# A change to a kernel

A Trainium2 kernel in raw Bass. Each change is traced through the code before it is run; then its result is given, and at the end why.

## The inputs

From the reference program:

~~~python
kernel_name = 'mk_xattn_ffn_d2_seqx_r4_5bd88a'
~~~

The reference program's inputs, by name, type and shape:

~~~text
x: float32 [4, 1024, 256]
ctx_768: float32 [4, 64, 192]
L0_xattn_w_q: float32 [256, 1024]
L0_xattn_w_kv: float32 [192, 2048]
L0_xattn_w_out: float32 [1024, 256]
L0_xattn_b_out: float32 [256]
L0_ffn_w_gate: float32 [768, 256]
L0_ffn_w_up: float32 [768, 256]
L0_ffn_w_down: float32 [256, 768]
L1_xattn_Wq: float32 [256, 1024]
L1_xattn_Wk: float32 [192, 1024]
L1_xattn_Wv: float32 [192, 1024]
L1_xattn_Wo: float32 [1024, 256]
L1_xattn_bo: float32 [256]
L1_xattn_q_down: float32 [256, 32]
L1_xattn_q_up: float32 [32, 1024]
L1_xattn_q_alpha: float32 [1]
L1_xattn_k_down: float32 [192, 32]
L1_xattn_k_up: float32 [32, 1024]
L1_xattn_k_alpha: float32 [1]
L1_xattn_v_down: float32 [192, 32]
L1_xattn_v_up: float32 [32, 1024]
L1_xattn_v_alpha: float32 [1]
L1_xattn_o_down: float32 [1024, 32]
L1_xattn_o_up: float32 [32, 256]
L1_xattn_o_alpha: float32 [1]
L1_xattn_Wk_ipa: float32 [192, 1024]
L1_xattn_Wv_ipa: float32 [192, 1024]
L1_ffn_Wr: float32 [256, 8]
L1_ffn_br: float32 [8]
L1_ffn_W1: float32 [8, 256, 1024]
L1_ffn_b1: float32 [8, 1024]
L1_ffn_W2: float32 [8, 1024, 256]
L1_ffn_b2: float32 [8, 256]
~~~

## The kernel

This version passes the check below. Parts that the changes do not touch are left out, as marked.

~~~python
from contextlib import ExitStack
import concourse.bass as bass
from concourse import mybir
F32 = mybir.dt.float32
I16 = mybir.dt.int16
I32 = mybir.dt.int32
U16 = mybir.dt.uint16
U32 = mybir.dt.uint32
F16 = mybir.dt.float16
ALU = mybir.AluOpType
ACT = mybir.ActivationFunctionType
AX = mybir.AxisListType
RMAX = bass.bass_isa.ReduceOp.max
P = 128
B, S, D = 4, 1024, 256
T = B * S
NT = T // P
DT = D // P
KV, C = 64, 192
C1 = C - P
H, HD = 16, 64
INNER = H * HD
NP = INNER // P
IPA = 4
RANK = 32
FF, QB = 768, 32
FT = FF // P
CH = 512
NC = T // CH
E, HID = 8, 1024
HT = HID // P
WN = D * HID // P
TR = 2 * P
CAP = T + TR
ROW = D + 2
NTL = (2 * T + E * (TR - 1)) // TR
EPS = 1e-5
EXPONENT = 0x7F800000
XN_SCALE = 1024.0
P_SCALE = 32768.0
MAGIC = 12582912.0
QACT = 32767.0
class Scope:
    taken = []
    def __init__(self, nc, tag):
        self.nc, self.tag, self.ctx = nc, tag, ExitStack()
    def __enter__(self):
        self.ctx.__enter__()
        return self
    def __exit__(self, *a):
        return self.ctx.__exit__(*a)
    def sb(self, name, shape, dt=F32):
        return self.ctx.enter_context(self.nc.sbuf_tensor(f"{self.tag}_{name}", shape, dt))
    def ps(self, name, shape, dt=F32):
        return self.ctx.enter_context(self.nc.psum_tensor(f"{self.tag}_{name}", shape, dt))
    def sem(self, name):
        sem = self.ctx.enter_context(self.nc.semaphore(f"{self.tag}_{name}"))
        self.taken.append(sem)
        return sem
    def block(self):
        return self.ctx.enter_context(self.nc.Block())
# ... lines 62 to 64 left out
        def _(sp):
            for sem in sems:
                sp.sem_clear(sem)
    sems.clear()
def need(eng, sem, n):
    if not (isinstance(n, int) and n <= 0):
        eng.wait_ge(sem, n)
# ... lines 72 to 79 left out
def there(t, n):
    return not isinstance(t, int) or 0 <= t < n
# ... lines 82 to 89 left out
        def _(sp):
            sp.dma_start(crow[:, :, :], ctx_in.rearrange("(r b) k c -> (b k) r c", r=2)).then_inc(cin, 16)
        @block.gpsimd
        def _(pool):
            nc.gpsimd.memset(ident[:, :], 0.0).then_inc(idz, 1)
            pool.wait_ge(idz, 1)
            nc.gpsimd.affine_select(out=ident[:, :], in_=ident[:, :], compare_op=ALU.not_equal, fill=1.0,
                                    base=0, pattern=[[-1, P]], channel_multiplier=1).then_inc(idr, 1)
        @block.tensor
        def _(pe):
            pe.wait_ge(idr, 1)
            pe.wait_ge(cin, 16)
            for r in range(2):
                nc.tensor.transpose(pT[:, 2 * r, :], crow[:, r, 0:P], ident[:, :])
                last = nc.tensor.transpose(pT[0:C1, 2 * r + 1, :], crow[:, r, P:C], ident[:, :])
            last.then_inc(ctx_t, 1)
        @block.vector
        def _(dve):
            dve.wait_ge(ctx_t, 1)
            for r in range(2):
                nc.vector.tensor_copy(ctxT[:, 0, r * P:(r + 1) * P], pT[:, 2 * r, :])
                nc.vector.tensor_copy(ctxT[0:C1, 1, r * P:(r + 1) * P], pT[0:C1, 2 * r + 1, :])
def prepare_attention(nc, tag, w, ctxT, ident, M, VW, unscale, x=None, x_res=None, stats=None, x_in=()):
    lora = "q_down" in w
    RING = 6
    with Scope(nc, tag) as s:
# ... lines 116 to 134 left out
        am, gm = s.sb("am", [P, 4]), s.sb("gm", [P, 4])
        bound, scale = s.sb("bound", [P, 2]), s.sb("scale", [P, 2])
        block = s.block()
        first, second = [], []
# ... lines 139 to 157 left out
        def _(sp):
            for loads, sem in ((first, early), (second, late)):
                if lora and loads is second:
                    sp.dma_start(up[:, :], w["q_up"]).then_inc(up_in, 16)
                for dst, src in loads:
                    sp.dma_start(dst, src).then_inc(sem, 16)
            for g, sem in enumerate(x_in):
                per = NT // (2 * B)
                sp.dma_start(x_res[:, per * g:per * g + per, :],
                             x.rearrange("b (p t) d -> p b t d", p=P)[:, g // 2, per * (g % 2):per * (g % 2 + 1), :]
                             ).then_inc(sem, 16)
            if lora:
                for n, key in enumerate(("k_up", "v_up")):
                    sp.wait_ge(used, n + 1)
                    sp.dma_start(up[:, :], w[key]).then_inc(up_in, 16)
        @block.gpsimd
        def _(pool):
            nc.gpsimd.memset(Kd[:, :, :, :], 0.0).then_inc(zero, 1)
            nc.gpsimd.memset(Vd[:, :, :, :], 0.0).then_inc(zero, 1)
            pool.wait_ge(am_r, 1)
            nc.gpsimd.partition_all_reduce(gm[:, :], am[:, :], P, RMAX).then_inc(gm_r, 1)
# ... lines 179 to 256 left out
        def _(dve):
# ... lines 258 to 321 left out
            then(nc.vector.tensor_scalar(bound[:, :].bitcast(I32), bound[:, :].bitcast(I32), EXPONENT, None, ALU.bitwise_and))
            then(nc.vector.reciprocal(scale[:, :], bound[:, :]))
            then(nc.vector.tensor_scalar(scale[:, :], scale[:, :], 16384.0, None, ALU.mult))
            nc.vector.tensor_scalar(unscale[:, 0:1], bound[:, 0:1], 2.0 ** -14 / XN_SCALE, None, ALU.mult)
            nc.vector.tensor_scalar(unscale[:, 1:2], bound[:, 1:2], 2.0 ** -14 / P_SCALE, None, ALU.mult)
            then(nc.vector.tensor_scalar(scale[:, 0:1], scale[:, 0:1], HD ** -0.5, None, ALU.mult))
            dve.sem_inc(sc_r, 1)
            m = 0
            for hi, lo, col in results:
# ... lines 331 to 333 left out
                nc.vector.scalar_tensor_tensor(out=lo, in0=ring[:, b, :].rearrange("p (b n) -> p b n", b=hi.shape[1]),
                                               scalar=scale[:, col:col + 1], in1=hi,
                                               op0=ALU.mult, op1=ALU.subtract).then_inc(moved, 1)
                if x_in:
# ... lines 338 to 343 left out
        def _(act):
            act.wait_ge(sc_r, 1)
            for m, (hi, lo, col) in enumerate(results):
                act.wait_ge(made, steps_before + m + 1)
                b = (steps_before + m) % RING
                nc.scalar.activation(hi, ring[:, b, :].rearrange("p (b n) -> p b n", b=hi.shape[1]), ACT.Copy,
                                     scale=scale[:, col:col + 1]).then_inc(hi_r, 1)
def rstd_of(nc, tag, stats, mv, rstd, nmr=None):
    with Scope(nc, tag) as s:
# ... lines 353 to 356 left out
        def _(dve):
            for t in range(NT):
                last = nc.vector.bn_aggr(mv[:, t, :], stats[:, t, :])
            last.then_inc(m, 1)
            dve.wait_ge(m, 1)
            nc.vector.tensor_scalar(ve[:, :], mv[:, :, 1], EPS, None, ALU.add).then_inc(a, 1)
            dve.wait_ge(b, 1)
            nc.vector.reciprocal(rstd[:, :], sd[:, :]).then_inc(c, 1)
            if nmr is not None:
                dve.wait_ge(c, 1)
                nc.vector.scalar_tensor_tensor(out=nmr[:, :], in0=mv[:, :, 0], scalar=-1.0, in1=rstd[:, :],
                                               op0=ALU.mult, op1=ALU.mult)
        @block.scalar
        def _(act):
            act.wait_ge(a, 1)
            nc.scalar.activation(sd[:, :], ve[:, :], ACT.Sqrt).then_inc(b, 1)
# ... lines 373 to 380 left out
def attention(nc, tag, groups, bias_in, x_res, mv, rstd, nmr, stats, ident, M, VW, unscale, experts_w=None, ssq=None):
    assert NT == 4 * E
    NG = len(groups)
    NS = 4
    with Scope(nc, tag) as s:
# ... lines 386 to 406 left out
        def tile(buf, t):
            return buf[:, bass.ds(t, 1), :].rearrange("p o d -> p (o d)")
        def turned(ps):
            return ps[:, 0:D].rearrange("p (d n) -> p d n", d=DT)
        @block.sync
        def _(sp):
            sp.dma_start(bias[:, :], bias_in.unsqueeze(0).to_broadcast([P, D])).then_inc(bias_s, 16)
            def load_half(m, e, j):
                src = experts_w[m]
                rows = src.shape[1] // 2
                sp.dma_start(half[j][:, :].rearrange("p (t n) -> p t n", n=src.shape[2]),
                             src[bass.ds(e, 1), j * rows:(j + 1) * rows, :].rearrange("o (t p) n -> p (o t) n", p=P)
                             ).then_inc(half_in[j], 16)
            if experts_w:
                for j in range(2):
                    load_half(0, 0, j)
                for m in range(2):
                    with nc.sync.Fori(1 - m, E, 1) as e:
                        for j in range(2):
                            sp.wait_ge(ssq_r, 2 * (m * E + e) + j - 1)
                            load_half(m, e, j)
# ... lines 428 to 479 left out
        def _(act):
            def norm(t, j):
                need(act, xT_r, t - 1)
                nc.scalar.activation(xn[:, j, :], tile(x_res, t), ACT.Identity, bias=nmr[:, bass.ds(t, 1)],
                                     scale=rstd[:, bass.ds(t, 1)]).then_inc(xn_r, 1)
            def high_x(t, j):
                act.wait_ge(xT_r, t + 1)
                need(act, sc_r, t - 1)
                nc.scalar.mul(xnT_hi[j][:, :, :], turned(ps_xT), XN_SCALE).then_inc(xhi_r, 1)
            def take_scores(t, j):
                act.wait_ge(sc_r, t + 1)
                need(act, pT_r, 2 * (t - 3))
                nc.scalar.copy(sc[j][:, :, :], ps_s[j % 2][:, :].rearrange("p (h k) -> p h k", h=H)).then_inc(ev_r, 1)
            def high_p(t, j):
                need(act, y_r, t - 1)
                for g in range(2):
                    act.wait_ge(pT_r, 2 * t + g + 1)
                    nc.scalar.mul(pT_hi[j][:, 4 * g:4 * g + 4, :], ps_p[:, 4 * g:4 * g + 4, :], P_SCALE).then_inc(phi_r, 1)
            def exps(t, j):
                act.wait_ge(sub_r, t + 1)
                nc.scalar.activation(sc[j][:, :, :], sc[j][:, :, :], ACT.Exp, scale=unscale[:, 0:1]).then_inc(exp_r, 1)
            def squares(t, j):
                act.wait_ge(half_in[j], 16 * (t // 2 + 1))
                act.sem_inc(arrived, 1)
                nc.scalar.activation(half[j][:, :], half[j][:, :], ACT.Square, accum_out=ssq[:, bass.ds(t, 1)]
                                     ).then_inc(ssq_r, 1)
            def step(k, j):
                if there(k + 4, NT):
                    norm(k + 4, j % 2)
                if there(k + 3, NT):
                    take_scores(k + 3, (j + 3) % NS)
                if there(k + 4, NT):
                    high_x(k + 4, j % 2)
                if there(k, NT):
                    high_p(k, j % 2)
                if there(k + 2, NT):
                    exps(k + 2, (j + 2) % NS)
                if experts_w and there(k, NT):
                    squares(k, j % 2)
            in_steps_by(nc.scalar, NT, 4, 0, NS, step)
# ... lines 520 to 541 left out
            def inverses(t, j):
                dve.wait_ge(sum_r, t + 1)
                nc.vector.reciprocal(ri[:, j, :, :], sm[:, j, :, :]).then_inc(ri_r, 1)
# ... lines 545 to 549 left out
            def statistics(t):
                dve.wait_ge(res_r, t + 1)
                nc.vector.bn_stats(tile(stats, t), tile(x_res, t))
# ... lines 553 to 555 left out
                if there(k + 1, NT):
                    sums(k + 1, (j + 1) % NS)
                if there(k - 2, NT):
                    statistics(k - 2)
                if there(k + 1, NT):
                    inverses(k + 1, (j + 1) % NS)
                if there(k + 3, NT):
                    maxima(k + 3, (j + 3) % NS)
                if there(k + 4, NT):
                    rest_x(k + 4, j % 2)
                if there(k, NT):
                    rest_p(k, j % 2)
            in_steps_by(nc.vector, NT, 4, 2, NS, step)
        @block.gpsimd
        def _(pool):
            def against(t, j, what, op, sem):
                for g, (lo, hi) in enumerate(groups):
                    part = sc[j][:, :, lo:hi]
                    last = nc.gpsimd.tensor_tensor(part, part, what[:, j, :, g].unsqueeze(2).to_broadcast([P, H, hi - lo]), op)
                last.then_inc(sem, 1)
            def subtract(t, j):
                pool.wait_ge(mx_r, t + 1)
                against(t, j, mx, ALU.subtract, sub_r)
            def normalise(t, j):
                pool.wait_ge(ri_r, t + 1)
                against(t, j, ri, ALU.mult, prob_r)
            def add_bias(t):
                pool.wait_ge(xn_r, t + 1)
                nc.gpsimd.tensor_tensor(tile(x_res, t), tile(x_res, t), bias[:, :], ALU.add).then_inc(xb_r, 1)
            def step(k, j):
                if there(k + 1, NT):
                    normalise(k + 1, (j + 1) % NS)
                if there(k + 3, NT):
                    subtract(k + 3, (j + 3) % NS)
                if there(k + 4, NT):
                    add_bias(k + 4)
            pool.wait_ge(bias_s, 16)
            in_steps_by(nc.gpsimd, NT, 4, 0, NS, step)
def quantise_weights(nc, w_gate, w_up, w_down, WgT, WuT, WdT, un, ident):
    NB = FF * D // (P * QB)
    with Scope(nc, "qw") as s:
        w = [s.sb(f"w{i}", [P, NB, QB]) for i in range(3)]
        am, sc, rs = s.sb("am", [P, NB]), s.sb("sc", [P, NB]), s.sb("rs", [P, NB])
        top, gtop, up = s.sb("top", [P, 3]), s.sb("gtop", [P, 3]), s.sb("up", [P, 3])
        ring = s.ps("ring", [P, 4, CH])
        loaded = [s.sem(f"loaded{i}") for i in range(3)]
        c, ready, made, moved, high, top_r, gtop_r, up_r = (
            s.sem(n) for n in ("c", "ready", "made", "moved", "high", "top_r", "gtop_r", "up_r"))
        block = s.block()
        def parts(m):
            i, g = divmod(m, 3)
            if i < 2:
                return i, [x[:, :, 2 * g * P:(2 * g + 2) * P] for x in (WgT, WuT)[i]]
            return i, [x[:, 2 * g:2 * g + 2, :] for x in WdT]
        def banked(m):
            return ring[:, m % 4, :].rearrange("p (d n) -> p d n", d=2)
        @block.sync
        def _(sp):
            for i, src in enumerate((w_gate, w_up, w_down)):
                sp.dma_start(w[i][:, :, :].rearrange("p (o b) q -> p o (b q)", o=src.shape[0] // P),
                             src.rearrange("(o p) i -> p o i", p=P)).then_inc(loaded[i], 16)
        @block.vector
        def _(dve):
            n = [0]
            def then(ins):
                n[0] += 1
                ins.then_inc(c, 1)
                dve.wait_ge(c, n[0])
            for i in range(3):
                dve.wait_ge(loaded[i], 16)
                wi, per = w[i][:, :, :], [P, NB, QB]
                then(nc.vector.tensor_reduce(am[:, :], wi, AX.X, ALU.max, apply_absolute_value=True))
                nc.vector.tensor_reduce(top[:, i:i + 1], am[:, :], AX.X, ALU.max).then_inc(top_r, 1)
                then(nc.vector.tensor_scalar(sc[:, :], am[:, :], 1.0 / 7.0, 1e-12, ALU.mult, ALU.max))
                then(nc.vector.reciprocal(rs[:, :], sc[:, :]))
                then(nc.vector.tensor_tensor(wi, wi, rs[:, :].unsqueeze(2).to_broadcast(per), ALU.mult))
                then(nc.vector.tensor_scalar(wi, wi, MAGIC, MAGIC, ALU.add, ALU.subtract))
                then(nc.vector.tensor_scalar(wi, wi, 7.0, -8.0, ALU.min, ALU.max))
                nc.vector.tensor_tensor(wi, wi, sc[:, :].unsqueeze(2).to_broadcast(per), ALU.mult).then_inc(ready, 1)
            dve.wait_ge(gtop_r, 1)
            then(nc.vector.tensor_scalar(gtop[:, :], gtop[:, :], 1e-20, None, ALU.max))
            then(nc.vector.tensor_scalar(gtop[:, :].bitcast(I32), gtop[:, :].bitcast(I32), EXPONENT, None, ALU.bitwise_and))
            nc.vector.tensor_scalar(un[:, :], gtop[:, :], 2.0 ** -14, None, ALU.mult)
            then(nc.vector.reciprocal(up[:, :], gtop[:, :]))
            then(nc.vector.tensor_scalar(up[:, :], up[:, :], 2.0 ** 14, None, ALU.mult))
            dve.sem_inc(up_r, 1)
            for m in range(9):
                i, (hi, lo) = parts(m)
                dve.wait_ge(high, m + 1)
                nc.vector.scalar_tensor_tensor(out=lo, in0=banked(m), scalar=up[:, i:i + 1], in1=hi,
                                               op0=ALU.mult, op1=ALU.subtract).then_inc(moved, 1)
        @block.scalar
        def _(act):
            act.wait_ge(up_r, 1)
            for m in range(9):
                i, (hi, lo) = parts(m)
                act.wait_ge(made, m + 1)
                nc.scalar.activation(hi, banked(m), ACT.Copy, scale=up[:, i:i + 1]).then_inc(high, 1)
        @block.gpsimd
        def _(pool):
            pool.wait_ge(top_r, 3)
            nc.gpsimd.partition_all_reduce(gtop[:, :], top[:, :], P, RMAX).then_inc(gtop_r, 1)
        @block.tensor
        def _(pe):
            m = 0
            for i in range(3):
                pe.wait_ge(ready, i + 1)
                src = w[i][:, :, :].rearrange("p (o b) q -> p o (b q)", o=DT if i == 2 else FT)
                for g in range(3):
                    if m >= 4:
                        pe.wait_ge(moved, m - 3)
                    for a in range(2):
                        for b in range(2):
                            if i < 2:
                                blk = src[:, 2 * g + b, a * P:(a + 1) * P]
                            else:
                                blk = src[:, b, (2 * g + a) * P:(2 * g + a + 1) * P]
                            last = nc.tensor.transpose(ring[:, m % 4, (2 * a + b) * P:(2 * a + b + 1) * P], blk, ident[:, :])
                    last.then_inc(made, 1)
                    m += 1
def quantise_input(nc, x_res, rstd, nmr, scale_x, inv, xT, ident):
    TC = CH // P
    with Scope(nc, "qx") as s:
        xn = [s.sb(f"xn{j}", [P, TC, D]) for j in range(2)]
        am, top, gm = s.sb("am", [P, NC]), s.sb("top", [P, 1]), s.sb("gm", [P, 1])
        ps = [s.ps(f"ps{j}", [P, DT, CH]) for j in range(2)]
        c, xn_r, am_r, top_r, gm_r, t_r, e_r = (
            s.sem(n) for n in ("c", "xn_r", "am_r", "top_r", "gm_r", "t_r", "e_r"))
        block = s.block()
        @block.scalar
        def _(act):
            for g in range(NC):
                need(act, t_r, g - 1)
                need(act, am_r, g - 1)
                for i in range(TC):
                    t = TC * g + i
                    last = nc.scalar.activation(xn[g % 2][:, i, :], x_res[:, t, :], ACT.Identity,
                                                bias=nmr[:, t:t + 1], scale=rstd[:, t:t + 1])
                last.then_inc(xn_r, 1)
        @block.tensor
        def _(pe):
            for g in range(NC):
                pe.wait_ge(xn_r, g + 1)
                need(pe, e_r, g - 1)
                for d in range(DT):
                    for i in range(TC):
                        last = nc.tensor.transpose(ps[g % 2][:, d, i * P:(i + 1) * P],
                                                   xn[g % 2][:, i, d * P:(d + 1) * P], ident[:, :])
                last.then_inc(t_r, 1)
        @block.vector
        def _(dve):
            def largest(g):
                dve.wait_ge(xn_r, g + 1)
                nc.vector.tensor_reduce(am[:, g:g + 1], xn[g % 2][:, :, :], AX.XY, ALU.max,
                                        apply_absolute_value=True).then_inc(am_r, 1)
            def keep(g):
                dve.wait_ge(t_r, g + 1)
                nc.vector.tensor_copy(xT[:, :, g * CH:(g + 1) * CH], ps[g % 2][:, :, :]).then_inc(e_r, 1)
            largest(0)
            for g in range(1, NC):
                largest(g)
                keep(g - 1)
            dve.wait_ge(am_r, NC)
            nc.vector.tensor_reduce(top[:, :], am[:, :], AX.X, ALU.max).then_inc(top_r, 1)
            keep(NC - 1)
            dve.wait_ge(gm_r, 1)
            nc.vector.tensor_scalar(scale_x[:, :], gm[:, :], 1.0 / QACT, 1e-12, ALU.mult, ALU.max).then_inc(c, 1)
            dve.wait_ge(c, 1)
            nc.vector.reciprocal(inv[:, :], scale_x[:, :])
        @block.gpsimd
        def _(pool):
            pool.wait_ge(top_r, 1)
            nc.gpsimd.partition_all_reduce(gm[:, :], top[:, :], P, RMAX).then_inc(gm_r, 1)
def gated_mlp(nc, x_res, stats, scale_x, inv, xT, xq, WgT, WuT, WdT, un, up_dram, gate):
    HF = FT // 2
    U = HF * CH
    NU = 2 * NC
    with Scope(nc, "gm") as s:
        gmax, umax, pmax = s.sb("gmax", [P, NU]), s.sb("umax", [P, NU]), s.sb("pmax", [P, NU])
        red = s.sb("red", [P, 3])
        allr = s.sb("allr", [P, 3])
        sc = s.sb("sc", [P, 10])
        SG, SU, SP, IU, IP, IG = range(6)
        CG, CU = 8, 9
        stg = [s.sb(f"stg{j}", [P, U]) for j in range(2)]
        gq = [s.sb(f"gq{j}", [P, U], I16) for j in range(2)]
        sq = [s.sb(f"sq{j}", [P, U], U16) for j in range(2)]
        ps = s.ps("bank", [P, FT, CH])
        def unit(u):
            return gate[:, u * U:(u + 1) * U]
        def banks(h):
            return ps[:, h * HF:(h + 1) * HF, :]
        def three(x):
            return x.rearrange("p (o n) -> p o n", o=HF)
        with Scope(nc, "gu") as z:
            lv = [x[:, 0:DT * CH].rearrange("p (d n) -> p d n", d=DT) for x in gq]
            lv_r, xhi_r, xlo_r = z.sem("lv_r"), z.sem("xhi_r"), z.sem("xlo_r")
            g_mm, g_ev, gm_s, c, cg_r = z.sem("g_mm"), z.sem("g_ev"), z.sem("gm_s"), z.sem("c"), z.sem("cg_r")
            u_mm, u_ev, u_red = z.sem("u_mm"), z.sem("u_ev"), z.sem("u_red")
            u_st = [z.sem(f"u_st{h}") for h in range(2)]
            gq_r, sig_r, sq_r, pr_r = z.sem("gq_r"), z.sem("sig_r"), z.sem("sq_r"), z.sem("pr_r")
            gred, gall, sg_r, pm_s = z.sem("gred"), z.sem("gall"), z.sem("sg_r"), z.sem("pm_s")
            block = z.block()
            def chunk(x, n):
                return x[:, :, n * CH:(n + 1) * CH]
            @block.tensor
            def _(pe):
                def half(w, h, c0, mm):
                    for o in range(h * HF, h * HF + HF):
                        n = 0
                        for d in range(DT):
                            for a, b in ((w[0], xq[0]), (w[1], xq[0]), (w[0], xq[1])):
                                last = nc.tensor.matmul(ps[:, o, :], a[:, d, o * P:(o + 1) * P], b[:, d, bass.ds(c0, CH)],
                                                        start=(n == 0), stop=(n == 3 * DT - 1))
                                n += 1
                    last.then_inc(mm, 1)
                pe.wait_ge(xlo_r, 1)
                for h in range(2):
                    half(WgT, h, 0, g_mm)
                with nc.tensor.Fori(1, NC, 1) as k:
                    pe.wait_ge(xlo_r, k + 1)
                    for h in range(2):
                        pe.wait_ge(g_ev, 2 * k + h - 1)
                        half(WgT, h, k * CH, g_mm)
                for h in range(2):
                    pe.wait_ge(g_ev, 2 * NC + h - 1)
                    half(WuT, h, 0, u_mm)
                with nc.tensor.Fori(1, NC, 1) as k:
                    for h in range(2):
                        pe.wait_ge(u_ev, 2 * k + h - 1)
                        half(WuT, h, k * CH, u_mm)
            @block.scalar
            def _(act):
                def high_x(n):
                    act.wait_ge(lv_r, n + 1)
                    nc.scalar.copy(chunk(xq[0], n), lv[n % 2]).then_inc(xhi_r, 1)
                def gate_out(u):
                    act.wait_ge(g_mm, u + 1)
                    if (u + 1) * U > NC * FT * CH - DT * T:
                        act.wait_ge(lv_r, NC)
                    nc.scalar.activation(three(unit(u)), banks(u % 2), ACT.Copy, scale=sc[:, CG:CG + 1]).then_inc(g_ev, 1)
                def up_out(u):
                    act.wait_ge(u_mm, u + 1)
                    if u >= 2:
                        act.wait_ge(u_st[u % 2], 16 * (u // 2))
                        act.wait_ge(u_red, u - 1)
                    nc.scalar.activation(three(stg[u % 2][:, :]), banks(u % 2), ACT.Copy,
                                         scale=sc[:, CU:CU + 1]).then_inc(u_ev, 1)
                def levels(u):
                    need(act, pr_r, u - 1)
                    nc.scalar.activation(gq[u % 2][:, :], unit(u), ACT.Copy, scale=sc[:, IG:IG + 1]).then_inc(gq_r, 1)
                def sigmoid(u):
                    act.wait_ge(gq_r, u + 1)
                    nc.scalar.activation(unit(u), gq[u % 2][:, :], ACT.Sigmoid, scale=sc[:, SG:SG + 1]).then_inc(sig_r, 1)
                high_x(0)
                high_x(1)
                act.wait_ge(cg_r, 1)
                for k in range(NC):
                    for h in range(2):
                        gate_out(2 * k + h)
                    if k + 2 < NC:
                        high_x(k + 2)
                act.wait_ge(sg_r, 2)
                levels(0)
                for u in range(NU):
                    up_out(u)
                    if u + 1 < NU:
                        levels(u + 1)
                    sigmoid(u)
            @block.vector
            def _(dve):
                def whole(n):
                    need(dve, xlo_r, n - 1)
                    nc.vector.tensor_scalar(lv[n % 2], chunk(xT, n), inv[:, 0:1], None, ALU.mult).then_inc(lv_r, 1)
                def rest_x(n):
                    dve.wait_ge(xhi_r, n + 1)
                    nc.vector.tensor_tensor(chunk(xq[1], n), lv[n % 2], chunk(xq[0], n),
                                            ALU.subtract).then_inc(xlo_r, 1)
                def gate_max(u):
                    dve.wait_ge(g_ev, u + 1)
                    nc.vector.tensor_reduce(gmax[:, u:u + 1], unit(u), AX.X, ALU.max,
                                            apply_absolute_value=True).then_inc(gm_s, 1)
                whole(0)
                whole(1)
                nc.vector.tensor_scalar(sc[:, CG:CU + 1], un[:, 0:2], scale_x[:, 0:1], None, ALU.mult).then_inc(cg_r, 1)
                rest_x(0)
                whole(2)
                rest_x(1)
                for k in range(NC):
                    if k + 3 < NC:
                        whole(k + 3)
                    if k + 2 < NC:
                        rest_x(k + 2)
                    for h in range(2):
                        gate_max(2 * k + h)
                dve.wait_ge(gm_s, NU)
                nc.vector.tensor_reduce(red[:, 0:1], gmax[:, :], AX.X, ALU.max).then_inc(gred, 1)
                dve.wait_ge(gall, 1)
                nc.vector.tensor_scalar(sc[:, SG:SG + 1], allr[:, 0:1], 1.0 / QACT, 1e-12, ALU.mult, ALU.max).then_inc(sg_r, 1)
                dve.wait_ge(sg_r, 1)
                nc.vector.reciprocal(sc[:, IG:IG + 1], sc[:, SG:SG + 1]).then_inc(sg_r, 1)
                def up_max(u):
                    dve.wait_ge(u_ev, u + 1)
                    nc.vector.tensor_reduce(umax[:, u:u + 1], stg[u % 2][:, :], AX.X, ALU.max,
                                            apply_absolute_value=True).then_inc(u_red, 1)
                def sig_levels(u):
                    dve.wait_ge(sig_r, u + 1)
                    nc.vector.tensor_scalar(sq[u % 2][:, :], unit(u), 65536.0, 65535.0, ALU.mult, ALU.min).then_inc(sq_r, 1)
                def product(u):
                    dve.wait_ge(sq_r, u + 1)
                    nc.vector.tensor_tensor(unit(u), gq[u % 2][:, :], sq[u % 2][:, :], ALU.mult).then_inc(pr_r, 1)
                def prod_max(u):
                    dve.wait_ge(pr_r, u + 1)
                    nc.vector.tensor_reduce(pmax[:, u:u + 1], unit(u), AX.X, ALU.max,
                                            apply_absolute_value=True).then_inc(pm_s, 1)
                for u in range(NU):
                    up_max(u)
                    sig_levels(u)
                    if u:
                        prod_max(u - 1)
                    product(u)
                prod_max(NU - 1)
                dve.wait_ge(pm_s, NU)
                dve.wait_ge(u_red, NU)
                nc.vector.tensor_reduce(red[:, 1:2], umax[:, :], AX.X, ALU.max)
                nc.vector.tensor_reduce(red[:, 2:3], pmax[:, :], AX.X, ALU.max).then_inc(gred, 1)
                dve.wait_ge(gall, 2)
                nc.vector.tensor_scalar(sc[:, SU:SU + 1], allr[:, 1:2], 1.0 / QACT, 1e-12, ALU.mult, ALU.max)
                nc.vector.tensor_scalar(sc[:, SP:SP + 1], allr[:, 2:3], sc[:, SG:SG + 1], 1.0 / (65536.0 * QACT),
                                        ALU.mult, ALU.mult).then_inc(c, 1)
                dve.wait_ge(c, 1)
                nc.vector.tensor_scalar(sc[:, SP:SP + 1], sc[:, SP:SP + 1], 1e-12, None, ALU.max).then_inc(c, 1)
                dve.wait_ge(c, 2)
                nc.vector.reciprocal(sc[:, IU:IU + 1], sc[:, SU:SU + 1])
                nc.vector.reciprocal(sc[:, IP:IP + 1], sc[:, SP:SP + 1]).then_inc(c, 1)
                dve.wait_ge(c, 3)
                nc.vector.tensor_scalar(sc[:, IP:IP + 1], sc[:, IP:IP + 1], sc[:, SG:SG + 1], 1.0 / 65536.0,
                                        ALU.mult, ALU.mult)
            @block.gpsimd
            def _(pool):
                pool.wait_ge(gred, 1)
                nc.gpsimd.partition_all_reduce(allr[:, 0:1], red[:, 0:1], P, RMAX).then_inc(gall, 1)
                pool.wait_ge(gred, 2)
                nc.gpsimd.partition_all_reduce(allr[:, 1:3], red[:, 1:3], P, RMAX).then_inc(gall, 1)
            @block.sync
            def _(sp):
                for u in range(NU):
                    sp.wait_ge(u_ev, u + 1)
                    sp.dma_start(up_dram[u, :, :], stg[u % 2][:, :]).then_inc(u_st[u % 2], 16)
                for h in range(2):
                    sp.wait_ge(u_st[h], 16 * NC)
        with Scope(nc, "go") as z:
            ld = [z.sem(f"ld{j}") for j in range(2)]
            um_r, gq_r, o_r, om_s, gred, gall, c = (
                z.sem(n) for n in ("um_r", "gq_r", "o_r", "om_s", "gred", "gall", "c"))
            uq = [x[:, :].bitcast(I16) for x in sq]
            block = z.block()
            @block.sync
            def _(sp):
                for u in range(NU):
                    need(sp, um_r, u - 1)
                    sp.dma_start(stg[u % 2][:, :], up_dram[u, :, :]).then_inc(ld[u % 2], 16)
            @block.scalar
            def _(act):
                for u in range(NU):
                    need(act, o_r, u - 1)
                    nc.scalar.activation(gq[u % 2][:, :], unit(u), ACT.Copy, scale=sc[:, IP:IP + 1]).then_inc(gq_r, 1)
                    act.wait_ge(ld[u % 2], 16 * (u // 2 + 1))
                    nc.scalar.activation(uq[u % 2], stg[u % 2][:, :], ACT.Copy, scale=sc[:, IU:IU + 1]).then_inc(um_r, 1)
            @block.vector
            def _(dve):
                def o_max(u):
                    dve.wait_ge(o_r, u + 1)
                    nc.vector.tensor_reduce(pmax[:, u:u + 1], unit(u), AX.X, ALU.max,
                                            apply_absolute_value=True).then_inc(om_s, 1)
                for u in range(NU):
                    dve.wait_ge(gq_r, u + 1)
                    dve.wait_ge(um_r, u + 1)
                    nc.vector.tensor_tensor(unit(u), gq[u % 2][:, :], uq[u % 2], ALU.mult).then_inc(o_r, 1)
                    if u:
                        o_max(u - 1)
                o_max(NU - 1)
                dve.wait_ge(om_s, NU)
                nc.vector.tensor_reduce(red[:, 0:1], pmax[:, :], AX.X, ALU.max).then_inc(gred, 1)
                dve.wait_ge(gall, 1)
                nc.vector.tensor_scalar(sc[:, 6:7], sc[:, SU:SU + 1], sc[:, SP:SP + 1], None, ALU.mult).then_inc(c, 1)
                dve.wait_ge(c, 1)
                nc.vector.tensor_scalar(sc[:, 7:8], allr[:, 0:1], sc[:, 6:7], 1.0 / QACT, ALU.mult, ALU.mult).then_inc(c, 1)
                dve.wait_ge(c, 2)
                nc.vector.tensor_scalar(sc[:, 7:8], sc[:, 7:8], 1e-12, None, ALU.max).then_inc(c, 1)
                dve.wait_ge(c, 3)
                nc.vector.reciprocal(sc[:, IG:IG + 1], sc[:, 7:8]).then_inc(c, 1)
                dve.wait_ge(c, 4)
                nc.vector.tensor_scalar(sc[:, IG:IG + 1], sc[:, IG:IG + 1], sc[:, 6:7], None, ALU.mult)
                nc.vector.tensor_scalar(sc[:, 7:8], sc[:, 7:8], un[:, 2:3], None, ALU.mult)
            @block.gpsimd
            def _(pool):
                pool.wait_ge(gred, 1)
                nc.gpsimd.partition_all_reduce(allr[:, 0:1], red[:, 0:1], P, RMAX).then_inc(gall, 1)
        with Scope(nc, "gd") as z:
            lv_r, ohi_r, olo_r, mm, ev = (z.sem(n) for n in ("lv_r", "ohi_r", "olo_r", "mm", "ev"))
            lv = [x[:, :].bitcast(I16) for x in stg]
            hi = [xq[0][:, j, 0:FT * CH] for j in range(2)]
            lo = [xq[1][:, j, 0:FT * CH] for j in range(2)]
            block = z.block()
            TC = CH // P
            @block.scalar
            def _(act):
                def whole(k):
                    need(act, olo_r, k - 1)
                    nc.scalar.activation(lv[k % 2], gate[:, k * FT * CH:(k + 1) * FT * CH], ACT.Copy,
                                         scale=sc[:, IG:IG + 1]).then_inc(lv_r, 1)
                def high(k):
                    act.wait_ge(lv_r, k + 1)
                    need(act, mm, TC * (k - 1))
                    nc.scalar.copy(hi[k % 2], lv[k % 2]).then_inc(ohi_r, 1)
                whole(0)
                for k in range(NC):
                    if k + 1 < NC:
                        whole(k + 1)
                    high(k)
            @block.vector
            def _(dve):
                def rest(k):
                    dve.wait_ge(ohi_r, k + 1)
                    nc.vector.tensor_tensor(lo[k % 2], lv[k % 2], hi[k % 2], ALU.subtract).then_inc(olo_r, 1)
                def residual(t):
                    dve.wait_ge(mm, t + 1)
                    nc.vector.scalar_tensor_tensor(out=x_res[:, t, :], in0=ps[:, t % TC, 0:D], scalar=sc[:, 7:8],
                                                   in1=x_res[:, t, :], op0=ALU.mult, op1=ALU.add).then_inc(ev, 1)
                def statistics(t):
                    dve.wait_ge(ev, t + 1)
                    nc.vector.bn_stats(stats[:, t, :], x_res[:, t, :])
                rest(0)
                for k in range(NC):
                    if k + 1 < NC:
                        rest(k + 1)
                    for t in range(TC * k, TC * k + TC):
                        residual(t)
                        if t:
                            statistics(t - 1)
                statistics(NT - 1)
            @block.tensor
            def _(pe):
                for k in range(NC):
                    pe.wait_ge(olo_r, k + 1)
                    for i in range(TC):
                        need(pe, ev, TC * (k - 1) + i + 1)
                        for o in range(FT):
                            at = slice(o * CH + i * P, o * CH + (i + 1) * P)
                            for n, (a, b) in enumerate(((hi, WdT[0]), (hi, WdT[1]), (lo, WdT[0]))):
                                last = nc.tensor.matmul(ps[:, i, 0:D], a[k % 2][:, at], b[:, o, :],
                                                        start=(o == 0 and n == 0), stop=(o == FT - 1 and n == 2))
                        last.then_inc(mm, 1)
def route(nc, w, b1T, x_res, mv, rstd, ident, w1, w2, ssq, unscale, xs, acc, table):
    TK = 8
    NK = NT // TK
    NB = 4
    assert E == 2 * NK
    with Scope(nc, "rt") as s:
        wr = s.sb("wr", [P, DT, E])
        brb = s.sb("brb", [P, E])
        b1r = s.sb("b1r", [E * HT, P])
        xn = s.sb("xn", [P, 2, D])
        xt = [s.sb(f"xt{j}", [P, DT, P]) for j in range(2)]
        scores = s.sb("scores", [P, TK, E])
        top = s.sb("top", [P, TK, 8])
        idx = s.sb("idx", [P, TK, 8], U32)
        idf = s.sb("idf", [P, TK, 2])
        eid = s.sb("eid", [P, E])
        oh = s.sb("oh", [P, 2, TK, E])
        ind, tot, incl = s.sb("ind", [P, TK, E]), s.sb("tot", [P, TK, E]), s.sb("incl", [P, TK, E])
        run = s.sb("run", [P, E])
        ones = s.sb("ones", [P, P])
        tri = s.sb("tri", [P, P])
        wt = s.sb("wt", [P, 2, TK])
        meta = s.sb("meta", [P, TK, 2, 2])
        posf = s.sb("posf", [P, TK, 2])
        pos = s.sb("pos", [P, TK, 2], U32)
        tok = s.sb("tok", [P, NT], U32)
        base = s.sb("base", [P, E])
        stage = [s.sb(f"stage{j}", [P, WN // 2]) for j in range(4)]
        bm, bmr = s.sb("bm", [P, 3, E]), s.sb("bmr", [P, 3, E])
        wpow = s.sb("wpow", [P, 2, E])
        wsc = s.sb("wsc", [P, 2, E])
        hp, hs = s.sb("hp", [P, E]), s.sb("hs", [P, E])
        pay = [s.sb(f"pay{j}", [P, 2, ROW]) for j in range(NB)]
        row_i = [s.sb(f"row{j}", [P, 2], U32) for j in range(NB)]
        pad = s.sb("pad", [P, ROW])
        ntf, nti, jump = s.sb("ntf", [P, E]), s.sb("nti", [P, E], I32), s.sb("jump", [P, E])
        cum = s.sb("cum", [P, E])
        tid = s.sb("tid", [P, NTL])
        ge = s.sb("ge", [P, NTL, E])
        tf = s.sb("tf", [P, 2, NTL])
        cnt = s.sb("cnt", [P, E], I32)
        ps_t = [s.ps(f"ps_t{j}", [P, CH]) for j in range(2)]
        ps_r = [s.ps(f"ps_r{j}", [P, CH]) for j in range(2)]
        ps_c = [s.ps(f"ps_c{j}", [P, CH]) for j in range(2)]
        (r_in, cst, xn_r, t_r, xt_r, sc_mm, sc_r, c, e_r, d_r, b1_t, b1_c, ind_r, rank_mm, cnt_r, padded,
         pay0, pay1, meta_r, acc_in) = (s.sem(n) for n in (
            "r_in", "cst", "xn_r", "t_r", "xt_r", "sc_mm", "sc_r", "c", "e_r", "d_r", "b1_t", "b1_c", "ind_r",
            "rank_mm", "cnt_r", "padded", "pay0", "pay1", "meta_r", "acc_in"))
        sent = [s.sem(f"sent{j}") for j in range(NB)]
        begun, arrived = s.sem("begun"), s.sem("arrived")
        half_in = [s.sem(f"half_in{j}") for j in range(4)]
        wsc_r, whi_r, wlo_r, bm_r, bmr_r, link, linked = (
            s.sem(n) for n in ("wsc_r", "whi_r", "wlo_r", "bm_r", "bmr_r", "link", "linked"))
        CONSTS = 10
        block = s.block()
        def tile(buf, t):
            return buf[:, bass.ds(t, 1), :].rearrange("p a d -> p (a d)")
        def split_half(part, e, m, h):
            return (w1, w2)[m][part][:, bass.ds(e, 1), h * (WN // 2):(h + 1) * (WN // 2)].rearrange("p a n -> p (a n)")
        def walk(eng, tile_step, chunk_step, all_counted=None):
            for i in range(TK):
                tile_step(i, None, i, (0, i // 4, i // 2 % 2) if i % 2 else None)
            chunk_step(0)
            with eng.Fori(1, NK, 1) as c:
# ... lines 1074 to 1081 left out
        def _(sp):
            sp.dma_start(wr[:, :, :], w["L1_ffn_Wr"].rearrange("(t p) e -> p t e", p=P)).then_inc(r_in, 16)
            sp.dma_start(brb[:, :], w["L1_ffn_br"].unsqueeze(0).to_broadcast([P, E])).then_inc(r_in, 16)
            sp.dma_start(b1r[:, :], w["L1_ffn_b1"].rearrange("e (t p) -> (e t) p", p=P)).then_inc(r_in, 16)
            def load_matrix(e, m):
                src = (w["L1_ffn_W1"], w["L1_ffn_W2"])[m]
                rows = src.shape[1] // 2
                for h in range(2):
                    q = 4 * e + 2 * m + h
                    need(sp, wlo_r, q - 3)
                    sp.dma_start(stage[2 * m + h][:, :].rearrange("p (t n) -> p t n", n=src.shape[2]),
                                 src[bass.ds(e, 1), h * rows:(h + 1) * rows, :].rearrange("o (t p) n -> p (o t) n", p=P)
                                 ).then_inc(half_in[2 * m + h], 16)
            for j in range(2):
                load_matrix(0, j)
            with nc.sync.Fori(1, 2, 1) as e:
                for j in range(2):
                    load_matrix(e, j)
            for g in range(B):
                sp.dma_start(acc[g * S:(g + 1) * S, :].rearrange("(p t) d -> p t d", p=P),
                             x_res[:, g * NT // B:(g + 1) * NT // B, :]).then_inc(acc_in, 16)
            with nc.sync.Fori(2, E, 1) as e:
                for j in range(2):
                    load_matrix(e, j)
            sp.wait_ge(cst, CONSTS)
            for q in range(TR // P):
                sp.dma_start(xs[E * CAP + q * P:E * CAP + (q + 1) * P, :], pad[:, :]).then_inc(padded, 16)
            sp.wait_ge(cnt_r, 1)
            for e in range(E):
                n = nc.sync.value_load(cnt[0:1, e:e + 1], min_val=0, max_val=T)
                for q in range(TR // P):
                    sp.dma_start(xs[bass.ds(n + (e * CAP + q * P), P), :], pad[:, :]).then_inc(padded, 16)
            sp.wait_ge(padded, 16 * (E + 1) * (TR // P))
            sp.wait_ge(acc_in, 16 * 4)
        @block.gpsimd
        def _(pool):
            g = nc.gpsimd
            pool.wait_ge(bm_r, 1)
            g.partition_all_reduce(bmr[:, :, :], bm[:, :, :], P, RMAX).then_inc(bmr_r, 1)
            g.iota(eid[:, :], pattern=[[1, E]], base=0, channel_multiplier=0,
                   allow_small_or_imprecise_dtypes=True).then_inc(cst, 1)
            g.iota(base[:, :], pattern=[[CAP, E]], base=0, channel_multiplier=0,
                   allow_small_or_imprecise_dtypes=True).then_inc(cst, 1)
            g.iota(tid[:, :], pattern=[[1, NTL]], base=0, channel_multiplier=0,
                   allow_small_or_imprecise_dtypes=True).then_inc(cst, 1)
            g.iota(tok[:, :].bitcast(I32), pattern=[[S, B], [1, NT // B]], base=0, channel_multiplier=NT // B).then_inc(cst, 1)
            g.memset(ones[:, :], 1.0).then_inc(cst, 1)
            g.memset(pad[:, 0:ROW - 1], 0.0).then_inc(cst, 1)
            g.iota(pad[:, ROW - 1:ROW].bitcast(I32), pattern=[[0, 1]], base=T, channel_multiplier=1).then_inc(cst, 1)
            g.memset(tri[:, :], 1.0).then_inc(cst, 1)
            pool.wait_ge(cst, 8)
            g.affine_select(out=tri[:, :], in_=tri[:, :], compare_op=ALU.is_gt, fill=0.0, base=0,
                            pattern=[[1, P]], channel_multiplier=-1).then_inc(cst, 1)
            g.memset(run[:, :], 0.0).then_inc(cst, 1)
            last_row = g.to_reg(E * CAP - 1)
            def send(t, j):
                pool.wait_ge(meta_r, t + 1)
                pool.wait_ge(pay0, t + 1)
                pool.wait_ge(pay1, t + 1)
                pool.sem_inc(begun, 1)
                for k in range(2):
                    g.indirect_dma_start(out=xs[:, :], out_offset=bass.IndirectOffsetOnAxis(ap=row_i[j][:, k:k + 1], axis=0),
                                         in_=pay[j][:, k, :], in_offset=None, bounds_check=last_row,
                                         oob_is_err=True).then_inc(sent[j], 16)
            with g.Fori(0, NT // NB, 1) as i:
                for j in range(NB):
                    send(NB * i + j, j)
            for j in range(NB):
                pool.wait_ge(sent[j], 32 * NT // NB)
        @block.tensor
        def _(pe):
            pe.wait_ge(r_in, 48)
            nc.tensor.transpose(ps_r[0][:, 0:E * HT], b1r[:, :], ident[0:E * HT, 0:E * HT]).then_inc(b1_t, 1)
            pe.wait_ge(b1_c, 1)
            def turn(t, j):
                pe.wait_ge(xn_r, t + 1)
                need(pe, xt_r, t - 1)
                for d in range(DT):
                    last = nc.tensor.transpose(ps_t[j][:, d * P:(d + 1) * P], xn[:, j, d * P:(d + 1) * P], ident[:, :])
                last.then_inc(t_r, 1)
            def score(t, j):
                pe.wait_ge(xt_r, t + 1)
                need(pe, sc_r, t - 1)
                for d in range(DT):
                    last = nc.tensor.matmul(ps_r[j][:, 0:E], xt[j][:, d, :], wr[:, d, :], start=(d == 0), stop=(d == DT - 1))
                last.then_inc(sc_mm, 1)
            def tile_step(i, r, t, half):
                if t is not None:
                    turn(t, i % 2)
                    if i >= 1:
                        score(t - 1, 1 - i % 2)
            def chunk_step(c):
                score(TK * c + TK - 1, 1)
                pe.wait_ge(ind_r, c + 1)
                pe.wait_ge(cst, CONSTS)
                nc.tensor.matmul(ps_c[0][:, 0:TK * E], tri[:, :], ind[:, :, :], start=True, stop=True).then_inc(rank_mm, 1)
                nc.tensor.matmul(ps_c[1][:, 0:TK * E], ones[:, :], ind[:, :, :], start=True, stop=True).then_inc(rank_mm, 1)
            walk(nc.tensor, tile_step, chunk_step)
        @block.scalar
        def _(act):
            def copy(t, j):
                act.wait_ge(t_r, t + 1)
                need(act, sc_mm, t - 1)
                nc.scalar.copy(xt[j][:, :, :], ps_t[j][:, 0:D].rearrange("p (d n) -> p d n", d=DT)).then_inc(xt_r, 1)
            def hi(e, m, h):
                act.wait_ge(half_in[2 * m + h], 16 * (e + 1))
                act.sem_inc(arrived, 1)
                nc.scalar.activation(split_half(0, e, m, h), stage[2 * m + h][:, :], ACT.Copy,
                                     scale=wsc[:, m, bass.ds(e, 1)]).then_inc(whi_r, 1)
            def copy_rows(t, j):
                act.wait_ge(pay0, t + 1)
                nc.scalar.copy(pay[j][:, 1, 0:D], pay[j][:, 0, 0:D]).then_inc(pay1, 1)
            def tile_step(i, r, t, half):
                if half:
                    hi(*half)
                if r is not None:
                    copy_rows(r, i % NB)
                if t is not None:
                    copy(t, i % 2)
            def chunk_step(c):
                act.wait_ge(d_r, c + 1)
                nc.scalar.activation(wt[:, 1, :], wt[:, 0, :], ACT.Exp).then_inc(e_r, 1)
            act.wait_ge(wsc_r, 1)
            walk(nc.scalar, tile_step, chunk_step)
        @block.vector
        def _(dve):
            v = nc.vector
            dve.wait_ge(r_in, 48)
            def layer_norm(dst, t):
                return v.tensor_scalar(dst, tile(x_res, t), mv[:, bass.ds(t, 1), 0:1].rearrange("p a b -> p (a b)"),
                                       rstd[:, bass.ds(t, 1)], ALU.subtract, ALU.mult)
            def norm(t, j):
                need(dve, t_r, t - 1)
                layer_norm(xn[:, j, :], t).then_inc(xn_r, 1)
            def score(t, i):
                dve.wait_ge(sc_mm, t + 1)
                v.tensor_tensor(scores[:, i, :], ps_r[i % 2][:, 0:E], brb[:, :], ALU.add).then_inc(sc_r, 1)
# ... lines 1219 to 1269 left out
            LINKS = 15
# ... lines 1271 to 1340 left out
def experts(nc, b2, b1T, x_res, w1, w2, unscale, ident, xs, acc, table):
    Q = TR // P
    with Scope(nc, "ex") as s:
# ... lines 1344 to 1361 left out
        def look_up(eng, what, i, top):
            return eng.value_load(table[0:1, what, bass.ds(i, 1)], min_val=0, max_val=top)
# ... lines 1364 to 1373 left out
        def _(sp):
            def load(i, j):
                r = look_up(nc.sync, 0, i, E * CAP // TR)
                need(sp, t_r, i - 1)
                need(sp, meta_r, i - 1)
                sp.dma_start(row[j][:, :, :], xs[bass.ds(r * TR, TR), :].rearrange("(q p) d -> p q d", p=P)
                             ).then_inc(row_in[j], 16)
            def step(k, j):
                if there(k + 3, NTL):
                    load(k + 3, (j + 1) % 2)
            load(0, 0)
            sp.dma_start(b2s, b2.unsqueeze(0).to_broadcast([P, E, D])).then_inc(b2_in, 16)
            in_pairs(nc.sync, 2, 0, step)
# ... lines 1387 to 1431 left out
        def _(act):
            def high_x(i, j):
                act.wait_ge(t_r, i + 1)
                need(act, h_mm, 2 * (i - 1))
                nc.scalar.mul(xT_hi[j][:, :, :], ps_t[:, :, :], XN_SCALE).then_inc(xhi_r, 1)
            def relu(i, j):
                e = look_up(nc.scalar, 1, i, E - 1)
                for g in range(2):
                    act.wait_ge(h_mm, 2 * i + g + 1)
                    need(act, hlo_r, 2 * (i - 1) + g + 1)
                    act.sem_inc(turned, 1)
                    for n in range(4 * g, 4 * g + 4):
                        last = nc.scalar.activation(hT[:, n, :], ps_h[:, n, :], ACT.Relu,
                                                    bias=b1T[:, bass.ds(e * HT + n, 1)], scale=unscale[:, 0, bass.ds(e, 1)])
                    last.then_inc(hf_r, 1)
            def step(k, j):
                if there(k + 2, NTL):
                    high_x(k + 2, j)
                if there(k + 1, NTL):
                    relu(k + 1, (j + 1) % 2)
            in_pairs(nc.scalar, 2, 0, step)
# ... lines 1453 to 1500 left out
        def _(pool):
            last_row = nc.gpsimd.to_reg(T - 1)
            def add(i, j):
                pool.wait_ge(yo_r, i + 1)
                for q in range(Q):
                    need(pool, added, 16 * (Q * i + q))
                    pool.sem_inc(begun, 1)
                    nc.gpsimd.indirect_dma_start(out=acc[:, :],
                                                 out_offset=bass.IndirectOffsetOnAxis(ap=mt[j][:, q, 1:2].bitcast(U32), axis=0),
                                                 in_=yo[j][:, q, :], in_offset=None, bounds_check=last_row, oob_is_err=False,
                                                 compute_op=ALU.add).then_inc(added, 16)
            in_pairs(nc.gpsimd, 0, 0, add)
            pool.wait_ge(added, 16 * Q * NTL)
def program(nc, w, out):
    Scope.taken.clear()
    with Scope(nc, "main") as s:
# ... lines 1517 to 1531 left out
        def cross(layer, weights, groups, bias):
            with Scope(nc, f"c{layer}") as z:
                M = [z.sb(f"M{i}", [P, DT, B, INNER], F16) for i in range(2)]
                VW = [z.sb(f"VW{i}", [P, B, NP, D], F16) for i in range(2)]
# ... lines 1536 to 1545 left out
        with Scope(nc, "f") as z:
# ... lines 1547 to 1555 left out
            up_dram = nc.dram_tensor("up_scratch", (2 * NC, P, FT // 2 * CH), F32, kind="Internal").ap()
# ... lines 1557 to 1559 left out
        with Scope(nc, "e") as z:
# ... lines 1561 to 1565 left out
            xs = nc.dram_tensor("xs", (E * CAP + TR, ROW), F32, kind="Internal").ap()
# ... lines 1567 to 1570 left out
def kernel(**inputs):
# ... lines 1572 to 1576 left out
    for name, a in inputs.items():
        a = np.ascontiguousarray(a)
        arrays[f"in_{name}"] = a
        aps[name] = nc.dram_tensor(f"in_{name}", a.shape, mybir.dt.from_np(a.dtype), kind="ExternalInput").ap()
    out = nc.dram_tensor("out_0", (B, S, D), F32, kind="ExternalOutput").ap()
# ... lines 1582 to 1585 left out
~~~

## The check

Each version is built for the chip and then run in the instruction-level simulator with its race detector on. The run must end, and the outputs must be finite and agree with the reference within bounds. A version can fail by a data race, a semaphore race, a deadlock, NaN or inf, wrong values, a read of memory that it has not written, or a refusal by the build. The simulator fills memory that was never written with NaN and refuses most reads of bytes that still belong to an earlier tile.

## Change 1, to the kernel above

~~~diff
--- before.py
+++ after.py
@@ -807,6 +807,9 @@
                 def sigmoid(u):
                     act.wait_ge(gq_r, u + 1)
                     nc.scalar.activation(unit(u), gq[u % 2][:, :], ACT.Sigmoid, scale=sc[:, SG:SG + 1]).then_inc(sig_r, 1)
+                def sig_levels(u):
+                    act.wait_ge(sig_r, u + 1)
+                    nc.scalar.activation(sq[u % 2][:, :], unit(u), ACT.Copy, scale=65536.0).then_inc(sq_r, 1)
                 high_x(0)
                 high_x(1)
                 act.wait_ge(cg_r, 1)
@@ -822,6 +825,8 @@
                     if u + 1 < NU:
                         levels(u + 1)
                     sigmoid(u)
+                    if u % 2:
+                        sig_levels(u)
             @block.vector
             def _(dve):
                 def whole(n):
@@ -870,7 +875,8 @@
                                             apply_absolute_value=True).then_inc(pm_s, 1)
                 for u in range(NU):
                     up_max(u)
-                    sig_levels(u)
+                    if u % 2 == 0:
+                        sig_levels(u)
                     if u:
                         prod_max(u - 1)
                     product(u)
~~~

### Trace

1. The hunks in diff order:
 - Hunk 1 adds an ACT helper `sig_levels(u)`. It waits `sig_r`, reads `unit(u)`, writes `sq[u % 2]` (U16) with Copy at scale 65536.0, and increments `sq_r`.
 - Hunk 2 calls it for odd u after `sigmoid(u)`.
 - Hunk 3 keeps the DVE `sig_levels(u)` for even u only.
 No shape, pool or bank changes.

2. Sizes: T=4096, CH=512, NC=8, NU=16, HF=3, U=1536. The odd trips are 1,3,...,15. `sq_r` still totals 16: 8 increments from DVE and 8 from ACT.

3. Are the new ACT operands legal? The input is fp32 in SBUF, the output is U16 in SBUF, and the scale is an immediate. `levels` already writes I16 by the same instruction kind. The DVE form clamped with `65535.0, ALU.min`; the new one does not. Only a sigmoid above about 0.99999 reaches 65535.5 after scaling. The Trainium skill does not say how an out-of-range conversion to U16 behaves, so a small value risk remains.

4. Who wrote `unit(u)` before the new read? `sigmoid(u)` on ACT did, and `act.wait_ge(sig_r, u + 1)` waits for its completion. `sig_r` is incremented only by ACT, in order. This read is ordered.

5. Can the ACT write to `sq[1]` hit an unfinished reader? For u=3 the old reader is `product(1)`. `levels(3)`, issued in trip 2, has `need(act, pr_r, 2)`, so `product(1)` has completed. For u=15, `levels(15)` waits `pr_r` 14, which covers `product(13)`. The write-after-read pair is ordered.

6. Does the new arrangement deadlock?
 - Trip 1: ACT runs `up_out(1)`, then `levels(2)` waiting `pr_r` 1. DVE supplies it through `sig_levels(0)` and `product(0)`. ACT then runs `sigmoid(1)` and `sig_levels(1)`, which feeds `product(1)`.
 - Trip 2: `levels(3)` waits `pr_r` 2, which `product(1)` supplies from the `sq_r` increment already issued.
 - Trip 7: `levels(8)` waits `pr_r` 7, from `product(6)`, whose sigmoid was issued in trip 6.
 - Trip 15 has no `levels(16)`.
 No cycle appears.

7. `sq_r` now has two producers. Can a DVE wait meant for an even increment be met by an ACT one? `product(0)` waits `sq_r` 1. ACT's first increment, for u=1, follows `levels(2)` and its wait `pr_r` 1, so `product(0)` has already finished. For u=7, `levels(8)` waits `pr_r` 7, so `product(6)` is done before ACT increments for 7. For u=13, `levels(14)` waits `pr_r` 13, so `product(12)` is done. Every odd trip up to 13 is ordered in this way.

8. The last odd trip differs: at u=15, `if u + 1 < NU` is false, so on ACT nothing waits `pr_r` 15. The last `pr_r` wait on ACT is `levels(15)` in trip 14, value 14, covering products 0..13 only. After it ACT issues `sigmoid(14)`, `up_out(15)`, `sigmoid(15)` and `sig_levels(15)`.

9. Do the waits of `up_out(15)` supply the missing order? `u_mm` 16 comes from PE, whose last wait is `u_ev` 14. `u_st[1]` 112 comes from stores that wait `u_ev`. `u_red` 14 comes from `up_max(13)` on DVE, which precedes `up_max(14)` and `sig_levels(14)`. None of them covers the DVE `sig_levels(14)`, and `sig_r` and `gq_r` are ACT's own.

10. Consequence: `sq_r` stands at 14 after trip 13. DVE's `sig_levels(14)` and ACT's `sig_levels(15)` can each raise it to 15, in either order. `product(14)` has `dve.wait_ge(sq_r, u + 1)`, value 15, so either increment meets it. If ACT's arrives first, the product may read `sq[0]` while `sig_levels(14)` is in flight. The Trainium skill says a same-engine Vector read-after-write is not made safe by queue order, so this wait was carrying that dependency.

11. The other direction: `product(15)` waits 16, which needs every increment, and `sig_levels(16)` does not exist. For earlier odd products, the next even increment is behind the product in the DVE queue. Those waits are unambiguous.

12. Ranking: the ambiguous `sq_r` wait at `product(14)` is present in the ordering whatever the timing, although real timing may let DVE increment first. The stale `sq[0]` read, a data race, follows from that same ambiguity. The missing clamp is weaker. The forecast is a semaphore race on `sq_r` in the last pair of units.

Verdict before the run: it fails with a semaphore race (chance of passing: 12 in 100).

### Result

The version failed with a semaphore race.

~~~text
SemaphoreRace: Activation (I-3389) increments semaphore 185:gu_sq_r from 15 to 16 and is not ordered after DVE (I-3564)'s wait for it >= 15, which can be met by DVE (I-3560) (incremented it to 15) and also by this update: on hardware the wait may pass after either.
~~~

## Trying a fix

Step 10 found it: I-3564 is `product(14)` waiting for 15, I-3560 is DVE's `sig_levels(14)`, and Activation's I-3389 is `sig_levels(15)`. The repair must order ACT's increment after the counted ones; a wait on `sq_r` for `u` does so without waiting for the product.

~~~diff
--- before.py
+++ after.py
@@ -810,4 +810,5 @@
                 def sig_levels(u):
                     act.wait_ge(sig_r, u + 1)
+                    act.wait_ge(sq_r, u)
                     nc.scalar.activation(sq[u % 2][:, :], unit(u), ACT.Copy, scale=65536.0).then_inc(sq_r, 1)
                 high_x(0)
~~~

ACT at u=15 now waits until `sq_r` is 15, so its increment follows all those that `product(14)` counts. The new wait needs only `sig_levels(14)` on DVE, whose `up_max(14)` and sigmoid inputs ACT issued earlier, so no cycle forms; earlier odd units behave alike. The remaining risk is the missing clamp: a sigmoid near 1 gives 65536.0 for a U16 output. That needs a gate value near 12 and is unlikely to decide the result. Chance of passing: 88 in 100.

The patched version passed the check.

The run confirms that the added wait clears the race and that all 16 units finish with correct values in the simulator; the patched version was not run on a chip, and the result does not show whether any sigmoid was large enough to need the clamp. The patch cures the fault, giving up only the overlap of ACT's last Copy with DVE's `sig_levels(14)`. "The repair must order ACT's increment after the counted ones" is too strong: placing it after `product(14)`'s wait, by `act.wait_ge(pr_r, u)`, would also do.

## Why change 1 failed

The deciding rule is settled from the tools' source: an increment that a `>=` wait did not count is safe when it is ordered after the wait, or after the increments that the wait counted. Before the change DVE alone raised `sq_r`, in queue order. After it, ACT's increment in `sig_levels(15)` was ordered neither after `product(14)`'s wait for 15 nor after DVE's increment in `sig_levels(14)`, which that wait counts.

Chip harm is unclear. The early pass defeats the only wait that holds the product until its `sq[0]` is complete, yet `prod_max(13)` lies between them, and the VectorE page of the Trainium skill measured that one intervening DVE op removes the stale read. Not run on a chip.

The trace in hindsight. Step 8 decided the case, by finding that "nothing waits `pr_r` 15" in ACT's last trip; step 9 then ruled out the waits of `up_out(15)`. Step 10 leaves out that `prod_max(13)` stands between `sig_levels(14)` and `product(14)`, so the stale `sq[0]` read is less firmly supported than the semaphore ambiguity. The missing clamp of step 3 is also in the patched version, whose ACT `sig_levels` is still unclamped, so it did no harm on these inputs in the simulator; its conversion on a chip stays open. No step rested on left-out lines.

To carry over. When part of a loop's work moves to another engine but keeps raising the same counting semaphore, check for every trip, above all the last, that the other producer's next increment is ordered after each `>=` wait it could meet, or after the increments that wait counts; a guard such as `if u + 1 < NU` can drop the wait that gave this order.
